# A change to a kernel

A Trainium2 kernel in raw Bass. Each change is traced through the code before it is run; then its result is given, and at the end why.

## The inputs

From the reference program:

~~~python
kernel_name = 'mk_dlrm_tower_d1_rec_r8_9a1bc7'
~~~

The reference program's inputs, by name, type and shape:

~~~text
dense_ctx: float32 [1024, 16]
ids: int32 [1024, 32]
tbl_0: float32 [125000, 16]
tbl_1: float32 [12500, 16]
tbl_2: float32 [125000, 16]
tbl_3: float32 [1000, 16]
tbl_4: float32 [1250, 16]
tbl_5: float32 [1250, 16]
tbl_6: float32 [1000, 16]
tbl_7: float32 [12500, 16]
tbl_8: float32 [12500, 16]
tbl_9: float32 [125000, 16]
tbl_10: float32 [12500, 16]
tbl_11: float32 [1250, 16]
tbl_12: float32 [12500, 16]
tbl_13: float32 [12500, 16]
tbl_14: float32 [125000, 16]
tbl_15: float32 [125000, 16]
tbl_16: float32 [1250, 16]
tbl_17: float32 [1000, 16]
tbl_18: float32 [12500, 16]
tbl_19: float32 [12500, 16]
tbl_20: float32 [12500, 16]
tbl_21: float32 [125000, 16]
tbl_22: float32 [1000, 16]
tbl_23: float32 [1000, 16]
tbl_24: float32 [125000, 16]
tbl_25: float32 [125000, 16]
tbl_26: float32 [1000, 16]
tbl_27: float32 [1000, 16]
tbl_28: float32 [1000, 16]
tbl_29: float32 [125000, 16]
tbl_30: float32 [1250, 16]
tbl_31: float32 [1000, 16]
W_top1: float32 [208, 512]
b_top1: float32 [512]
W_top2: float32 [512, 256]
b_top2: float32 [256]
W_top3: float32 [256, 1]
L0_rec_W0: float32 [32, 32, 64]
L0_rec_W1: float32 [32, 64, 64]
L0_rec_W2: float32 [32, 64, 64]
~~~

## The kernel

This version passes the check below.

~~~python
from contextlib import ExitStack
import concourse.bass as bass
from concourse import mybir
F32 = mybir.dt.float32
BF16 = mybir.dt.bfloat16
I32 = mybir.dt.int32
ALU = mybir.AluOpType
ACT = mybir.ActivationFunctionType
AXX = mybir.AxisListType.X
P = 128
BATCH, FIELDS, DIM, UNITS = 1024, 32, 16, 64
QUADS = 4
PAIRS = 16
JS = BATCH // PAIRS // QUADS
GCOLS = JS * DIM
COLS = QUADS * GCOLS
HALF = COLS // 2
ROWS = HALF // DIM
SUMS = 5
SQ = 2 * SUMS
TS, SS = FIELDS // 4, UNITS // 32
RING = 4
BANKS = 4
GATHERED = 16 * JS
REPLICATED = 16 * 4
STACKED = 16 * QUADS
LOOPS = (PAIRS - 2) // 2
MLP1, MLP2 = 512, 256
def cin_tower(nc, ids, base, table, pick, w0_ab, w0, w1, w2, dense, wt1, bt1, wt2, bt2, wt3, out):
    ctx = ExitStack()
    with ctx:
        def sb(name, shape, dt=F32):
            return ctx.enter_context(nc.sbuf_tensor(name, shape, dt))
        def sem(name):
            return ctx.enter_context(nc.semaphore(name))
        ids_sb = sb("ids_sb", [P, BATCH // QUADS], I32)
        base_sb = sb("base_sb", [P, 1], I32)
        rows_sb = sb("rows_sb", [P, BATCH // QUADS], I32)
        emb = [sb(f"emb{b}", [P, GCOLS]) for b in range(2)]
        rest = sb("rest", [P, GCOLS])
        split = sb("split", [P, 3, GCOLS], BF16)
        stack = [sb(f"stack{b}", [3 * FIELDS, COLS], BF16) for b in range(2)]
        xrep = [sb(f"xrep{b}", [P, TS, COLS]) for b in range(2)]
        x_dram = nc.dram_tensor("x_scratch", (2, FIELDS, COLS), F32, kind="Internal").ap()
        pick_sb = sb("pick_sb", [3 * FIELDS, SUMS * P], BF16)
        w0_sb = sb("w0_sb", [P, SUMS, UNITS])
        w1_sb = sb("w1_sb", [P, TS, SS, UNITS])
        w2_sb = sb("w2_sb", [P, TS, SS, UNITS])
        squares = sb("squares", [P, SUMS, COLS])
        prod = [sb(f"prod{r}", [P, SS, COLS]) for r in range(RING)]
        y = [sb(f"y{n}", [P, HALF]) for n in range(3)]
        yrep1 = sb("yrep1", [P, SS, COLS])
        yrep2 = [sb(f"yrep2_{b}", [P, SS, COLS]) for b in range(2)]
        zt = sb("zt", [P, 3, PAIRS * ROWS])
        pick_f = prod[0][0:3 * FIELDS, 0, 0:SUMS * P]
        w0_a = prod[1][:, 0, 0:4 * UNITS]
        w0_b = prod[1][:, 0, 4 * UNITS:8 * UNITS]
        w0_diag = prod[1][0:FIELDS, 1, 0:UNITS]
        w0_rsum = prod[1][0:FIELDS, 1, UNITS:2 * UNITS]
        w0_csum = prod[1][0:FIELDS, 1, 2 * UNITS:3 * UNITS]
        w0_rows = prod[2][0:FIELDS, :, :].rearrange("m s n -> m (s n)")
        w0_cols = prod[3][0:FIELDS, :, :].rearrange("m s n -> m (s n)")
        wt1_sb = sb("wt1_sb", [P, 3, MLP1])
        wtd_sb = sb("wtd_sb", [DIM, MLP1])
        wt2_sb = sb("wt2_sb", [P, MLP1 // P, MLP2])
        wt3_sb = sb("wt3_sb", [P, MLP2 // P])
        bt1_sb = sb("bt1_sb", [P, MLP1 // P])
        bt2_sb = sb("bt2_sb", [P, MLP2 // P])
        dense_sb = sb("dense_sb", [DIM, 2, PAIRS * ROWS])
        h1 = xrep[0][:, 0:4, :].rearrange("p k (c n) -> p k c n", c=2)
        h2 = xrep[1][:, 0:2, :].rearrange("p k (c n) -> p k c n", c=2)
        score = yrep1[0:1, 0, :]
        acc = [ctx.enter_context(nc.psum_tensor(f"acc{n}", [P, HALF], F32)) for n in range(3)]
        sums = [ctx.enter_context(nc.psum_tensor(f"sums{n}", [P, HALF], F32)) for n in range(BANKS)]
        ids_in = sem("ids_in")
        rows_ready = sem("rows_ready")
        gathered = [sem(f"gathered{b}") for b in range(2)]
        split_step = sem("split_step")
        stack_in = [sem(f"stack_in{b}") for b in range(2)]
        x_stored = [sem(f"x_stored{b}") for b in range(2)]
        xrep_in = [[sem(f"xrep_in{b}_{t}") for t in range(TS)] for b in range(2)]
        pick_in = sem("pick_in")
        pick_ready = sem("pick_ready")
        w0_in = sem("w0_in")
        w0_step = sem("w0_step")
        w12_in = sem("w12_in")
        mlp_in = sem("mlp_in")
        sums_ready = sem("sums_ready")
        squared = sem("squared")
        layer0_done = sem("layer0_done")
        relued = [sem(f"relued{n}") for n in range(3)]
        reduced = [sem(f"reduced{n}") for n in range(3)]
        yrep1_in = sem("yrep1_in")
        yrep2_in = [sem(f"yrep2_in{b}") for b in range(2)]
        prod_ready = sem("prod_ready")
        prod_used = sem("prod_used")
        h1_done = sem("h1_done")
        h1_ready = sem("h1_ready")
        h2_done = sem("h2_done")
        h2_ready = sem("h2_ready")
        y_done = sem("y_done")
        y_ready = sem("y_ready")
        out_stored = sem("out_stored")
        def uses(half, par, ahead):
            return half + (par + ahead) // 2 + 1
        block = ctx.enter_context(nc.Block())
        @block.gpsimd
        def _(pool):
            pool.wait_ge(ids_in, 32)
            nc.gpsimd.tensor_tensor(rows_sb[:], ids_sb[:], base_sb[:].to_broadcast([P, BATCH // QUADS]),
                                    ALU.add).then_inc(rows_ready, 1)
            pool.wait_ge(rows_ready, 1)
            for p in range(PAIRS):
                par = p % 2
                if p >= 2:
                    pool.wait_ge(x_stored[par], 16 * (p // 2))
                    pool.wait_ge(split_step, 4 * (p - 1))
                for j in range(JS):
                    nc.gpsimd.indirect_dma_start(
                        emb[par][:, j * DIM:j * DIM + DIM], None, table,
                        bass.IndirectOffsetOnAxis(ap=rows_sb[:, JS * p + j:JS * p + j + 1], axis=0),
                    ).then_inc(gathered[par], 16)
                now = emb[par][:]
                pool.wait_ge(gathered[par], GATHERED * (p // 2 + 1))
                if p >= 1:
                    pool.wait_ge(stack_in[1 - par], STACKED * ((p + 1) // 2))
                nc.gpsimd.tensor_copy(split[:, 0, :], now).then_inc(split_step, 1)
                pool.wait_ge(split_step, 4 * p + 1)
                nc.gpsimd.tensor_tensor(rest[:], now, split[:, 0, :], ALU.subtract).then_inc(split_step, 1)
                pool.wait_ge(split_step, 4 * p + 2)
                nc.gpsimd.tensor_copy(split[:, 1, :], rest[:]).then_inc(split_step, 1)
                pool.wait_ge(split_step, 4 * p + 3)
                nc.gpsimd.tensor_tensor(split[:, 2, :], rest[:], split[:, 1, :], ALU.subtract).then_inc(split_step, 1)
        @block.sync
        def _(sp):
            def store_x(p, par, half):
                sp.wait_ge(gathered[par], GATHERED * (half + 1))
                sp.dma_start(x_dram[par].rearrange("m (q x) -> q m x", q=QUADS), emb[par][:]
                             ).then_inc(x_stored[par], 16)
            def load_stack(p, par, half):
                sp.wait_ge(split_step, 4 * p + 4)
                for q in range(QUADS):
                    sp.dma_start(stack[par][:, GCOLS * q:GCOLS * q + GCOLS],
                                 split[FIELDS * q:FIELDS * q + FIELDS, :, :]).then_inc(stack_in[par], 16)
            def load_xrep(p, par, half, before):
                sp.wait_ge(x_stored[par], 16 * (half + 1))
                sp.nop(nofuse=True)
                for t in range(TS):
                    if before is not None:
                        sp.wait_ge(prod_ready, before + t + 1)
                    src = x_dram[par:par + 1, 4 * t:4 * t + 4, :].to_broadcast([32, 4, COLS])
                    sp.dma_start(xrep[par][:, t, :], src).then_inc(xrep_in[par][t], 16)
            sp.dma_start(ids_sb[:], ids).then_inc(ids_in, 16)
            sp.dma_start(base_sb[:], base).then_inc(ids_in, 16)
            sp.dma_start(w0_a, w0_ab[:, 0, :]).then_inc(w0_in, 16)
            sp.dma_start(w0_b, w0_ab[:, 1, :]).then_inc(w0_in, 16)
            sp.dma_start(w0_diag, bass.AP(w0.tensor, w0.offset, [[(FIELDS + 1) * UNITS, FIELDS], [1, UNITS]])
                         ).then_inc(w0_in, 16)
            sp.dma_start(w0_rows, w0.rearrange("m h k -> m (h k)")).then_inc(w0_in, 16)
            sp.dma_start(w0_cols.rearrange("h (m k) -> h m k", k=UNITS), w0.rearrange("m h k -> h m k")
                         ).then_inc(w0_in, 16)
            store_x(0, 0, 0)
            load_stack(0, 0, 0)
            load_xrep(0, 0, 0, None)
            store_x(1, 1, 0)
            load_stack(1, 1, 0)
            load_xrep(1, 1, 0, None)
            sp.wait_ge(prod_ready, TS)
            store_x(2, 0, 1)
            load_stack(2, 0, 1)
            with sp.Fori(0, LOOPS - 1) as i:
                for par in (1, 0):
                    p = 2 * i + 2 - par
                    half = i + 1 - par
                    load_xrep(p + 1, 1 - par, half + par, 16 * p)
                    store_x(p + 2, par, half + 1)
                    load_stack(p + 2, par, half + 1)
            p = PAIRS - 3
            load_xrep(p + 1, 0, p // 2 + 1, 16 * p)
            store_x(p + 2, 1, p // 2 + 1)
            load_stack(p + 2, 1, p // 2 + 1)
            p = PAIRS - 2
            load_xrep(p + 1, 1, p // 2, 16 * p)
            sp.wait_ge(y_ready, 1)
            sp.dma_start(out, score).then_inc(out_stored, 16)
            sp.wait_ge(out_stored, 16)
        @block.scalar
        def _(act):
            def replicate(dst, src, arrived):
                pitch = src.ap[0][0]
                for s in range(SS):
                    for c in range(2):
                        act.dma_start(dst[:, s, HALF * c:HALF * c + HALF],
                                      bass.AP(src.tensor, src.offset + (UNITS * c + 32 * s) * pitch,
                                              [[pitch, 32], [0, 4], [1, HALF]])).then_inc(arrived, 16)
            def squares_of(p, par):
                if not (isinstance(p, int) and p < 1):
                    act.wait_ge(layer0_done, p)
                for i in range(SQ):
                    k, c = i // 2, i % 2
                    n = P if k < SUMS - 1 else FIELDS
                    act.wait_ge(sums_ready, SQ * p + i + 1)
                    nc.scalar.activation(squares[0:n, k, HALF * c:HALF * c + HALF],
                                         sums[(SQ * par + i) % BANKS][0:n, :], ACT.Square).then_inc(squared, 1)
            def relu0(p):
                act.wait_ge(layer0_done, p + 1)
                if not (isinstance(p, int) and p < 1):
                    act.wait_ge(reduced[0], p)
                    act.wait_ge(yrep1_in, REPLICATED * p)
                nc.scalar.activation(y[0][:], acc[0][:], ACT.Relu).then_inc(relued[0], 1)
                act.wait_ge(relued[0], p + 1)
                if not (isinstance(p, int) and p < 1):
                    act.wait_ge(prod_ready, 16 * (p - 1) if not (isinstance(p, int) and p == 1) else TS)
                replicate(yrep1, y[0][:], yrep1_in)
            def relu1(p, par, half):
                act.wait_ge(prod_used, 16 * p if not (isinstance(p, int) and p < 1) else TS)
                if not (isinstance(p, int) and p < 1):
                    act.wait_ge(reduced[1], p)
                    act.wait_ge(yrep2_in[1 - par], REPLICATED * uses(half, par, -1))
                nc.scalar.activation(y[1][:], acc[1][:], ACT.Relu).then_inc(relued[1], 1)
                act.wait_ge(relued[1], p + 1)
                if not (isinstance(p, int) and p < 2):
                    act.wait_ge(prod_ready, 16 * p - 8)
                replicate(yrep2[par], y[1][:], yrep2_in[par])
            def relu2(p, used):
                act.wait_ge(prod_used, used)
                if not (isinstance(p, int) and p < 1):
                    act.wait_ge(reduced[2], p)
                nc.scalar.activation(y[2][:], acc[2][:], ACT.Relu).then_inc(relued[2], 1)
            act.dma_start(pick_f, pick).then_inc(pick_in, 16)
            act.dma_start(w1_sb[:].rearrange("p t s k -> p (t s k)"), w1).then_inc(w12_in, 16)
            act.dma_start(w2_sb[:].rearrange("p t s k -> p (t s k)"), w2).then_inc(w12_in, 16)
            for c in range(2):
                act.dma_start(wt1_sb[UNITS * c:UNITS * c + UNITS],
                              wt1[0:3 * UNITS].rearrange("(l k) n -> k l n", k=UNITS)).then_inc(mlp_in, 16)
            act.dma_start(wtd_sb[:], wt1[3 * UNITS:3 * UNITS + DIM]).then_inc(mlp_in, 16)
            act.dma_start(wt2_sb[:], wt2.rearrange("(t p) n -> p t n", p=P)).then_inc(mlp_in, 16)
            act.dma_start(wt3_sb[:], wt3).then_inc(mlp_in, 16)
            act.dma_start(bt1_sb[:], bt1).then_inc(mlp_in, 16)
            act.dma_start(bt2_sb[:], bt2).then_inc(mlp_in, 16)
            act.dma_start(dense_sb[:].rearrange("f c n -> f (c n)"), dense).then_inc(mlp_in, 16)
            squares_of(0, 0)
            relu0(0)
            squares_of(1, 1)
            relu1(0, 0, 0)
            relu0(1)
            with act.Fori(0, LOOPS) as i:
                for par in (1, 0):
                    p = 2 * i + 2 - par
                    half = i + 1 - par
                    squares_of(p + 1, 1 - par)
                    relu1(p, par, half)
                    relu0(p + 1)
                    relu2(p - 1, 16 * p + 8)
            last = PAIRS - 1
            relu1(last, 1, last // 2)
            relu2(last - 1, 16 * last + 8)
            relu2(last, 16 * last + 16)
            act.wait_ge(mlp_in, 16 * 8)
            for m in range(MLP1 // P):
                for c in range(2):
                    act.wait_ge(h1_done, 2 * m + c + 1)
                    nc.scalar.activation(h1[:, m, c, :], (acc + sums)[(2 * m + c) % 6][:], ACT.Relu,
                                         bias=bt1_sb[:, m:m + 1]).then_inc(h1_ready, 1)
            for m in range(MLP2 // P):
                for c in range(2):
                    act.wait_ge(h2_done, 2 * m + c + 1)
                    nc.scalar.activation(h2[:, m, c, :], (acc + sums)[(2 + 2 * m + c) % 6][:], ACT.Relu,
                                         bias=bt2_sb[:, m:m + 1]).then_inc(h2_ready, 1)
            act.wait_ge(y_done, 1)
            for c in range(2):
                last_copy = nc.scalar.copy(score[:, HALF * c:HALF * c + HALF], acc[c][0:1, :])
            last_copy.then_inc(y_ready, 1)
        @block.vector
        def _(dve):
            def products(at, t, xr, yr):
                if not (isinstance(at, int) and at < RING):
                    dve.wait_ge(prod_used, at - RING + 1)
                nc.vector.tensor_tensor(prod[t % RING][:], xr[:, t:t + 1, :].to_broadcast([P, SS, COLS]), yr[:],
                                        ALU.mult).then_inc(prod_ready, 1)
            def reduce_d(n, p):
                dve.wait_ge(relued[n], p + 1)
                nc.vector.tensor_reduce(zt[:, n, bass.ds(p * ROWS, ROWS)],
                                        y[n][:].rearrange("p (r d) -> p r d", d=DIM), AXX,
                                        ALU.add).then_inc(reduced[n], 1)
            def layer1(p, par, half, at, y2=True):
                dve.wait_ge(yrep1_in, REPLICATED * (p + 1))
                for t in range(TS):
                    dve.wait_ge(xrep_in[par][t], 16 * (half + 1))
                    products(at + t, t, xrep[par], yrep1)
                    if t == 2 and y2:
                        reduce_d(2, p - 2)
            def layer2(p, par, half, at, y1, y0):
                dve.wait_ge(yrep2_in[par], REPLICATED * (half + 1))
                for t in range(TS):
                    products(at + t, t, xrep[par], yrep2[par])
                    if t == 1 and y1 is not None:
                        reduce_d(1, y1)
                    if t == 5 and y0 is not None:
                        reduce_d(0, y0)
            dve.wait_ge(pick_in, 16)
            nc.vector.tensor_copy(pick_sb[:], pick_f).then_inc(pick_ready, 1)
            dve.wait_ge(w0_in, 16 * 5)
            pairs_w = w0_sb[:, 0:4, :].rearrange("p u k -> p (u k)")
            diag_w = w0_sb[0:FIELDS, 4, :]
            nc.vector.tensor_tensor(w0_a, w0_a, w0_b, ALU.add).then_inc(w0_step, 1)
            nc.vector.tensor_reduce(w0_rsum, w0_rows.rearrange("m (h k) -> m k h", k=UNITS), AXX,
                                    ALU.add).then_inc(w0_step, 1)
            nc.vector.tensor_reduce(w0_csum, w0_cols.rearrange("h (m k) -> h k m", k=UNITS), AXX,
                                    ALU.add).then_inc(w0_step, 1)
            dve.wait_ge(w0_step, 3)
            nc.vector.tensor_scalar_mul(pairs_w, w0_a, 0.5).then_inc(w0_step, 1)
            nc.vector.tensor_tensor(w0_rsum, w0_rsum, w0_csum, ALU.add).then_inc(w0_step, 1)
            dve.wait_ge(w0_step, 5)
            nc.vector.tensor_scalar_mul(w0_sb[96:128, 3, :], w0_sb[96:128, 3, :], 0.5).then_inc(w0_step, 1)
            nc.vector.tensor_scalar_mul(w0_rsum, w0_rsum, -0.5).then_inc(w0_step, 1)
            dve.wait_ge(w0_step, 7)
            nc.vector.scalar_tensor_tensor(out=diag_w, in0=w0_diag, scalar=2.0, in1=w0_rsum, op0=ALU.mult,
                                           op1=ALU.add).then_inc(w0_step, 1)
            dve.wait_ge(w0_step, 8)
            reduce_d(0, 0)
            layer1(0, 0, 0, 0, y2=False)
            reduce_d(1, 0)
            reduce_d(0, 1)
            layer1(1, 1, 0, TS, y2=False)
            layer2(0, 0, 0, 2 * TS, 1, 2)
            layer1(2, 0, 1, 3 * TS)
            layer2(1, 1, 0, 4 * TS, 2, 3)
            with dve.Fori(1, LOOPS) as i:
                for par in (1, 0):
                    p = 2 * i + 2 - par
                    half = i + 1 - par
                    layer1(p, par, half, 16 * p - 8)
                    layer2(p - 1, 1 - par, half + par - 1, 16 * p, p, p + 1)
            last = PAIRS - 1
            layer1(last, 1, last // 2, 16 * last - 8)
            layer2(last - 1, 0, last // 2, 16 * last, last, None)
            dve.wait_ge(yrep2_in[1], REPLICATED * (last // 2 + 1))
            for t in range(TS):
                products(16 * last + 8 + t, t, xrep[1], yrep2[1])
                if t == 2:
                    reduce_d(2, last - 1)
            reduce_d(2, last)
        @block.tensor
        def _(pe):
            def pair_sums(p, par, k):
                for c in range(2):
                    i = 2 * k + c
                    if not (isinstance(p, int) and SQ * p + i < BANKS):
                        pe.wait_ge(squared, SQ * p + i - BANKS + 1)
                    n = P if k < SUMS - 1 else FIELDS
                    nc.tensor.matmul(sums[(SQ * par + i) % BANKS][0:n, :], pick_sb[:, P * k:P * k + n],
                                     stack[par][:, HALF * c:HALF * c + HALF], start=True,
                                     stop=True).then_inc(sums_ready, 1)
            def layer0(p, k):
                if k == 0 and not (isinstance(p, int) and p < 1):
                    pe.wait_ge(relued[0], p)
                pe.wait_ge(squared, SQ * p + 2 * k + 2)
                n = P if k < SUMS - 1 else FIELDS
                for c in range(2):
                    mm = nc.tensor.matmul(acc[0][UNITS * c:UNITS * c + UNITS, :], w0_sb[0:n, k, :],
                                          squares[0:n, k, HALF * c:HALF * c + HALF], start=(k == 0),
                                          stop=(k == SUMS - 1))
                if k == SUMS - 1:
                    mm.then_inc(layer0_done, 1)
            def contract(at, t, w, to):
                pe.wait_ge(prod_ready, at + t + 1)
                for s in range(SS):
                    for c in range(2):
                        mm = nc.tensor.matmul(to[UNITS * c:UNITS * c + UNITS, :], w[:, t, s, :],
                                              prod[t % RING][:, s, HALF * c:HALF * c + HALF],
                                              start=(t == 0 and s == 0), stop=(t == TS - 1 and s == SS - 1))
                    if s == SS - 1:
                        mm.then_inc(prod_used, 1)
            def layer1(p, at, par_next):
                if not (isinstance(p, int) and p < 1):
                    pe.wait_ge(relued[1], p)
                for t in range(TS):
                    contract(at, t, w1_sb, acc[1])
                    if t == 0 and par_next is not None:
                        pe.wait_ge(stack_in[par_next[0]], STACKED * par_next[1])
                    if t < SUMS and par_next is not None:
                        pair_sums(p + 1, par_next[0], t)
            def layer2(p, at, next_pair):
                if not (isinstance(p, int) and p < 1):
                    pe.wait_ge(relued[2], p)
                for t in range(TS):
                    contract(at, t, w2_sb, acc[2])
                    if next_pair is not None:
                        for k in ((0, 1), (2, 3), (4,))[t] if t < 3 else ():
                            layer0(next_pair, k)
            pe.wait_ge(pick_ready, 1)
            pe.wait_ge(stack_in[0], STACKED)
            pe.wait_ge(w0_step, 8)
            for k in range(SUMS):
                pair_sums(0, 0, k)
                if k:
                    layer0(0, k - 1)
            layer0(0, SUMS - 1)
            pe.wait_ge(w12_in, 32)
            layer1(0, 0, (1, 1))
            for k in range(SUMS):
                layer0(1, k)
            layer1(1, TS, (0, 2))
            layer2(0, 2 * TS, 2)
            layer1(2, 3 * TS, (1, 2))
            layer2(1, 4 * TS, 3)
            with pe.Fori(1, LOOPS) as i:
                for par in (1, 0):
                    p = 2 * i + 2 - par
                    half = i + 1 - par
                    layer1(p, 16 * p - 8, (1 - par, uses(half, par, 1)))
                    layer2(p - 1, 16 * p, p + 1)
            last = PAIRS - 1
            layer1(last, 16 * last - 8, None)
            layer2(last - 1, 16 * last, None)
            layer2(last, 16 * last + 8, None)
            banks = acc + sums
            pe.wait_ge(mlp_in, 16 * 8)
            pe.wait_ge(relued[2], PAIRS)
            for n in range(3):
                pe.wait_ge(reduced[n], PAIRS)
            for m in range(MLP1 // P):
                for n in range(4):
                    for c in range(2):
                        i = 2 * m + c
                        if n == 0 and i >= 6:
                            pe.wait_ge(h1_ready, i - 5)
                        lhs = wt1_sb[UNITS * c:UNITS * c + UNITS, n] if n < 3 else wtd_sb[:]
                        rhs = zt[UNITS * c:UNITS * c + UNITS, n, :] if n < 3 else dense_sb[:, c, :]
                        mm = nc.tensor.matmul(banks[i % 6][:], lhs[:, P * m:P * m + P], rhs, start=(n == 0),
                                              stop=(n == 3))
                        if n == 3:
                            mm.then_inc(h1_done, 1)
            for m in range(MLP2 // P):
                for c in range(2):
                    i = 2 * m + c
                    pe.wait_ge(h1_ready, 7 + c)
                    for k in range(MLP1 // P):
                        mm = nc.tensor.matmul(banks[(2 + i) % 6][:], wt2_sb[:, k, P * m:P * m + P], h1[:, k, c, :],
                                              start=(k == 0), stop=(k == MLP1 // P - 1))
                    mm.then_inc(h2_done, 1)
            pe.wait_ge(h2_ready, 4)
            for c in range(2):
                for k in range(MLP2 // P):
                    mm = nc.tensor.matmul(acc[c][0:1, :], wt3_sb[:, k:k + 1], h2[:, k, c, :], start=(k == 0),
                                          stop=(k == MLP2 // P - 1))
            mm.then_inc(y_done, 1)
def kernel(**inputs):
    import numpy as np
    import concourse.bacc as bacc
    from concourse.bass_utils import run_bass_kernel_spmd
    x = {k: np.asarray(v) for k, v in inputs.items()}
    tables = [x[f"tbl_{f}"] for f in range(FIELDS)]
    starts = np.cumsum([0] + [t.shape[0] for t in tables[:-1]]).astype(np.int32)
    pick = np.zeros((FIELDS, 3, SUMS, P), np.float32)
    m = np.arange(FIELDS)
    first, second = [], []
    for u in range(4):
        for i in range(4):
            h = (m + 4 * u + i + 1) % FIELDS
            pick[m, :, u, FIELDS * i + m] = 1.0
            pick[h, :, u, FIELDS * i + m] = 1.0
            first.append(m)
            second.append(h)
    pick[m, :, 4, m] = 1.0
    first, second = np.concatenate(first), np.concatenate(second)
    w0 = x["L0_rec_W0"]
    w0_ab = np.stack([w0[first, second], w0[second, first]]).reshape(2, 4, P, UNITS).transpose(2, 0, 1, 3)
    def product_weights(w):
        return w.reshape(TS, 4, SS, 32, UNITS).transpose(3, 1, 0, 2, 4).reshape(P, TS * SS * UNITS)
    arrays = {
        "ids": x["ids"].reshape(BATCH // QUADS, P).T,
        "base": np.tile(starts, QUADS).reshape(P, 1),
        "table": np.concatenate(tables, axis=0),
        "pick": pick.reshape(3 * FIELDS, SUMS * P),
        "w0_ab": w0_ab.reshape(P, 2, 4 * UNITS),
        "w0": w0,
        "w1": product_weights(x["L0_rec_W1"]),
        "w2": product_weights(x["L0_rec_W2"]),
        "dense": x["dense_ctx"].reshape(PAIRS, JS, 2, 2, DIM).transpose(4, 2, 0, 3, 1).reshape(DIM, BATCH),
        "wt1": x["W_top1"],
        "bt1": x["b_top1"].reshape(MLP1 // P, P).T,
        "wt2": x["W_top2"],
        "bt2": x["b_top2"].reshape(MLP2 // P, P).T,
        "wt3": x["W_top3"].reshape(MLP2 // P, P).T,
    }
    arrays = {k: np.ascontiguousarray(v) for k, v in arrays.items()}
    nc = bacc.Bacc("TRN2", target_bir_lowering=False, num_devices=1)
    args = [nc.dram_tensor(f"in_{k}", v.shape, mybir.dt.from_np(v.dtype), kind="ExternalInput").ap()
            for k, v in arrays.items()]
    out = nc.dram_tensor("out_score", (1, BATCH), F32, kind="ExternalOutput").ap()
    cin_tower(nc, *args, out)
    got = run_bass_kernel_spmd(nc, [{f"in_{k}": v for k, v in arrays.items()}], core_ids=[0]).results[0]["out_score"]
    return got.reshape(2, PAIRS, 2, JS).transpose(1, 3, 0, 2).reshape(BATCH, 1)
~~~

## The check

Each version is built for the chip and then run in the instruction-level simulator with its race detector on. The run must end, and the outputs must be finite and agree with the reference within bounds. A version can fail by a data race, a semaphore race, a deadlock, NaN or inf, wrong values, a read of memory that it has not written, or a refusal by the build. The simulator fills memory that was never written with NaN and refuses most reads of bytes that still belong to an earlier tile.

## Change 1, to the kernel above

~~~diff
--- before.py
+++ after.py
@@ -20,12 +20,13 @@
 SQ = 2 * SUMS
 TS, SS = FIELDS // 4, UNITS // 32
 RING = 4
-BANKS = 4
+BANKS = 2
 GATHERED = 16 * JS
 REPLICATED = 16 * 4
 STACKED = 16 * QUADS
 LOOPS = (PAIRS - 2) // 2
 MLP1, MLP2 = 512, 256
+GROUP = 2 * BATCH // PAIRS
 def cin_tower(nc, ids, base, table, pick, w0_ab, w0, w1, w2, dense, wt1, bt1, wt2, bt2, wt3, out):
     ctx = ExitStack()
     with ctx:
@@ -36,10 +37,8 @@
         ids_sb = sb("ids_sb", [P, BATCH // QUADS], I32)
         base_sb = sb("base_sb", [P, 1], I32)
         rows_sb = sb("rows_sb", [P, BATCH // QUADS], I32)
-        emb = [sb(f"emb{b}", [P, GCOLS]) for b in range(2)]
-        rest = sb("rest", [P, GCOLS])
-        split = sb("split", [P, 3, GCOLS], BF16)
-        stack = [sb(f"stack{b}", [3 * FIELDS, COLS], BF16) for b in range(2)]
+        emb = [sb(f"emb{b}", [P, 3, GCOLS]) for b in range(2)]
+        stack = [sb(f"stack{b}", [3 * FIELDS, COLS]) for b in range(2)]
         xrep = [sb(f"xrep{b}", [P, TS, COLS]) for b in range(2)]
         x_dram = nc.dram_tensor("x_scratch", (2, FIELDS, COLS), F32, kind="Internal").ap()
         pick_sb = sb("pick_sb", [3 * FIELDS, SUMS * P], BF16)
@@ -51,7 +50,7 @@
         y = [sb(f"y{n}", [P, HALF]) for n in range(3)]
         yrep1 = sb("yrep1", [P, SS, COLS])
         yrep2 = [sb(f"yrep2_{b}", [P, SS, COLS]) for b in range(2)]
-        zt = sb("zt", [P, 3, PAIRS * ROWS])
+        zt = sb("zt", [P, 3, PAIRS, ROWS])
         pick_f = prod[0][0:3 * FIELDS, 0, 0:SUMS * P]
         w0_a = prod[1][:, 0, 0:4 * UNITS]
         w0_b = prod[1][:, 0, 4 * UNITS:8 * UNITS]
@@ -60,21 +59,24 @@
         w0_csum = prod[1][0:FIELDS, 1, 2 * UNITS:3 * UNITS]
         w0_rows = prod[2][0:FIELDS, :, :].rearrange("m s n -> m (s n)")
         w0_cols = prod[3][0:FIELDS, :, :].rearrange("m s n -> m (s n)")
-        wt1_sb = sb("wt1_sb", [P, 3, MLP1])
-        wtd_sb = sb("wtd_sb", [DIM, MLP1])
+        wt1_sb = sb("wt1_sb", [P, 2, MLP1])
         wt2_sb = sb("wt2_sb", [P, MLP1 // P, MLP2])
         wt3_sb = sb("wt3_sb", [P, MLP2 // P])
         bt1_sb = sb("bt1_sb", [P, MLP1 // P])
         bt2_sb = sb("bt2_sb", [P, MLP2 // P])
-        dense_sb = sb("dense_sb", [DIM, 2, PAIRS * ROWS])
-        h1 = xrep[0][:, 0:4, :].rearrange("p k (c n) -> p k c n", c=2)
-        h2 = xrep[1][:, 0:2, :].rearrange("p k (c n) -> p k c n", c=2)
-        score = yrep1[0:1, 0, :]
+        feat = sb("feat", [P, 2, GROUP])
+        h1 = sb("h1", [P, MLP1 // P, GROUP])
+        h2 = sb("h2", [P, MLP2 // P, GROUP])
+        score = sb("score", [1, BATCH])
         acc = [ctx.enter_context(nc.psum_tensor(f"acc{n}", [P, HALF], F32)) for n in range(3)]
         sums = [ctx.enter_context(nc.psum_tensor(f"sums{n}", [P, HALF], F32)) for n in range(BANKS)]
+        h1_acc = ctx.enter_context(nc.psum_tensor("h1_acc", [P, MLP1 // P, GROUP], F32))
+        h2_acc = ctx.enter_context(nc.psum_tensor("h2_acc", [P, 4, GROUP], F32))
+        score_acc = ctx.enter_context(nc.psum_tensor("score_acc", [P, 4, GROUP], F32))
         ids_in = sem("ids_in")
         rows_ready = sem("rows_ready")
         gathered = [sem(f"gathered{b}") for b in range(2)]
+        split_first = sem("split_first")
         split_step = sem("split_step")
         stack_in = [sem(f"stack_in{b}") for b in range(2)]
         x_stored = [sem(f"x_stored{b}") for b in range(2)]
@@ -94,15 +96,18 @@
         yrep2_in = [sem(f"yrep2_in{b}") for b in range(2)]
         prod_ready = sem("prod_ready")
         prod_used = sem("prod_used")
+        feat_in = sem("feat_in")
         h1_done = sem("h1_done")
         h1_ready = sem("h1_ready")
         h2_done = sem("h2_done")
         h2_ready = sem("h2_ready")
-        y_done = sem("y_done")
-        y_ready = sem("y_ready")
+        score_done = sem("score_done")
+        score_ready = sem("score_ready")
         out_stored = sem("out_stored")
         def uses(half, par, ahead):
             return half + (par + ahead) // 2 + 1
+        def upper(x):
+            return x.bitcast(BF16)[:, 1::2]
         block = ctx.enter_context(nc.Block())
         @block.gpsimd
         def _(pool):
@@ -114,34 +119,33 @@
                 par = p % 2
                 if p >= 2:
                     pool.wait_ge(x_stored[par], 16 * (p // 2))
-                    pool.wait_ge(split_step, 4 * (p - 1))
+                    pool.wait_ge(stack_in[par], STACKED * (p // 2))
                 for j in range(JS):
                     nc.gpsimd.indirect_dma_start(
-                        emb[par][:, j * DIM:j * DIM + DIM], None, table,
+                        emb[par][:, 0, j * DIM:j * DIM + DIM], None, table,
                         bass.IndirectOffsetOnAxis(ap=rows_sb[:, JS * p + j:JS * p + j + 1], axis=0),
                     ).then_inc(gathered[par], 16)
-                now = emb[par][:]
-                pool.wait_ge(gathered[par], GATHERED * (p // 2 + 1))
                 if p >= 1:
-                    pool.wait_ge(stack_in[1 - par], STACKED * ((p + 1) // 2))
-                nc.gpsimd.tensor_copy(split[:, 0, :], now).then_inc(split_step, 1)
-                pool.wait_ge(split_step, 4 * p + 1)
-                nc.gpsimd.tensor_tensor(rest[:], now, split[:, 0, :], ALU.subtract).then_inc(split_step, 1)
-                pool.wait_ge(split_step, 4 * p + 2)
-                nc.gpsimd.tensor_copy(split[:, 1, :], rest[:]).then_inc(split_step, 1)
-                pool.wait_ge(split_step, 4 * p + 3)
-                nc.gpsimd.tensor_tensor(split[:, 2, :], rest[:], split[:, 1, :], ALU.subtract).then_inc(split_step, 1)
+                    pool.wait_ge(gathered[par], GATHERED * (p // 2 + 1))
+                    for part in range(2):
+                        if part == 1:
+                            pool.wait_ge(split_step, 2 * p - 1)
+                        nc.gpsimd.tensor_tensor(emb[par][:, part + 1, :], emb[par][:, part, :],
+                                                upper(emb[par][:, part, :]), ALU.subtract).then_inc(split_step, 1)
         @block.sync
         def _(sp):
             def store_x(p, par, half):
                 sp.wait_ge(gathered[par], GATHERED * (half + 1))
-                sp.dma_start(x_dram[par].rearrange("m (q x) -> q m x", q=QUADS), emb[par][:]
+                sp.dma_start(x_dram[par].rearrange("m (q x) -> q m x", q=QUADS), emb[par][:, 0, :]
                              ).then_inc(x_stored[par], 16)
             def load_stack(p, par, half):
-                sp.wait_ge(split_step, 4 * p + 4)
+                if isinstance(p, int) and p < 1:
+                    sp.wait_ge(split_first, 2)
+                else:
+                    sp.wait_ge(split_step, 2 * p)
                 for q in range(QUADS):
                     sp.dma_start(stack[par][:, GCOLS * q:GCOLS * q + GCOLS],
-                                 split[FIELDS * q:FIELDS * q + FIELDS, :, :]).then_inc(stack_in[par], 16)
+                                 emb[par][FIELDS * q:FIELDS * q + FIELDS, :, :]).then_inc(stack_in[par], 16)
             def load_xrep(p, par, half, before):
                 sp.wait_ge(x_stored[par], 16 * (half + 1))
                 sp.nop(nofuse=True)
@@ -150,6 +154,25 @@
                         sp.wait_ge(prod_ready, before + t + 1)
                     src = x_dram[par:par + 1, 4 * t:4 * t + 4, :].to_broadcast([32, 4, COLS])
                     sp.dma_start(xrep[par][:, t, :], src).then_inc(xrep_in[par][t], 16)
+            def load_z01(g):
+                for n in range(2):
+                    for c in range(2):
+                        sp.dma_start(feat[UNITS * n:UNITS * n + UNITS, 0, :].rearrange(
+                            "k (p c r) -> k c p r", p=2, c=2)[:, c],
+                            zt[UNITS * c:UNITS * c + UNITS, n, bass.ds(2 * g, 2), :]).then_inc(feat_in, 16)
+            def load_z2(g):
+                for c in range(2):
+                    sp.dma_start(feat[0:UNITS, 1, :].rearrange("k (p c r) -> k c p r", p=2, c=2)[:, c],
+                                 zt[UNITS * c:UNITS * c + UNITS, 2, bass.ds(2 * g, 2), :]).then_inc(feat_in, 16)
+                sp.dma_start(feat[UNITS:UNITS + DIM, 1, :], dense[:, bass.ds(g * GROUP, GROUP)]).then_inc(feat_in, 16)
+            def load_features(g):
+                sp.wait_ge(reduced[2], 2 * g + 2)
+                sp.nop(nofuse=True)
+                if not (isinstance(g, int) and g < 1):
+                    sp.wait_ge(h1_done, g)
+                    sp.nop(nofuse=True)
+                load_z01(g)
+                load_z2(g)
             sp.dma_start(ids_sb[:], ids).then_inc(ids_in, 16)
             sp.dma_start(base_sb[:], base).then_inc(ids_in, 16)
             sp.dma_start(w0_a, w0_ab[:, 0, :]).then_inc(w0_in, 16)
@@ -168,21 +191,35 @@
             sp.wait_ge(prod_ready, TS)
             store_x(2, 0, 1)
             load_stack(2, 0, 1)
-            with sp.Fori(0, LOOPS - 1) as i:
+            for p in (1, 2):
+                load_xrep(p + 1, 1 - p % 2, (p + 1) // 2, 16 * p)
+                store_x(p + 2, p % 2, p // 2 + 1)
+                load_stack(p + 2, p % 2, p // 2 + 1)
+            with sp.Fori(1, LOOPS - 1) as i:
                 for par in (1, 0):
                     p = 2 * i + 2 - par
                     half = i + 1 - par
                     load_xrep(p + 1, 1 - par, half + par, 16 * p)
                     store_x(p + 2, par, half + 1)
                     load_stack(p + 2, par, half + 1)
+                    if par == 1:
+                        load_features(i - 1)
             p = PAIRS - 3
             load_xrep(p + 1, 0, p // 2 + 1, 16 * p)
             store_x(p + 2, 1, p // 2 + 1)
             load_stack(p + 2, 1, p // 2 + 1)
+            load_features(PAIRS // 2 - 3)
             p = PAIRS - 2
             load_xrep(p + 1, 1, p // 2, 16 * p)
-            sp.wait_ge(y_ready, 1)
-            sp.dma_start(out, score).then_inc(out_stored, 16)
+            load_features(PAIRS // 2 - 2)
+            g = PAIRS // 2 - 1
+            sp.wait_ge(reduced[1], PAIRS)
+            sp.wait_ge(h1_done, g)
+            load_z01(g)
+            sp.wait_ge(reduced[2], PAIRS)
+            load_z2(g)
+            sp.wait_ge(score_ready, PAIRS // 2)
+            sp.dma_start(out, score[:]).then_inc(out_stored, 16)
             sp.wait_ge(out_stored, 16)
         @block.scalar
         def _(act):
@@ -227,50 +264,67 @@
                 if not (isinstance(p, int) and p < 1):
                     act.wait_ge(reduced[2], p)
                 nc.scalar.activation(y[2][:], acc[2][:], ACT.Relu).then_inc(relued[2], 1)
+            def rectify_h1(g):
+                act.wait_ge(h1_done, g + 1)
+                if not (isinstance(g, int) and g < 1):
+                    act.wait_ge(h2_done, g)
+                for m in range(MLP1 // P):
+                    nc.scalar.activation(h1[:, m, :], h1_acc[:, m, :], ACT.Relu,
+                                         bias=bt1_sb[:, m:m + 1]).then_inc(h1_ready, 1)
+            def rectify_h2(g):
+                act.wait_ge(h2_done, g + 1)
+                if not (isinstance(g, int) and g < 1):
+                    act.wait_ge(score_done, g)
+                for m in range(MLP2 // P):
+                    nc.scalar.activation(h2[:, m, :], h2_acc[:, m, :], ACT.Relu,
+                                         bias=bt2_sb[:, m:m + 1]).then_inc(h2_ready, 1)
+            def keep_score(g):
+                act.wait_ge(score_done, g + 1)
+                nc.scalar.copy(score[:, bass.ds(g * GROUP, GROUP)], score_acc[0:1, 0, :]).then_inc(score_ready, 1)
             act.dma_start(pick_f, pick).then_inc(pick_in, 16)
             act.dma_start(w1_sb[:].rearrange("p t s k -> p (t s k)"), w1).then_inc(w12_in, 16)
             act.dma_start(w2_sb[:].rearrange("p t s k -> p (t s k)"), w2).then_inc(w12_in, 16)
-            for c in range(2):
-                act.dma_start(wt1_sb[UNITS * c:UNITS * c + UNITS],
-                              wt1[0:3 * UNITS].rearrange("(l k) n -> k l n", k=UNITS)).then_inc(mlp_in, 16)
-            act.dma_start(wtd_sb[:], wt1[3 * UNITS:3 * UNITS + DIM]).then_inc(mlp_in, 16)
+            act.dma_start(wt1_sb[:, 0, :], wt1[0:P]).then_inc(mlp_in, 16)
+            act.dma_start(wt1_sb[0:UNITS + DIM, 1, :], wt1[P:P + UNITS + DIM]).then_inc(mlp_in, 16)
             act.dma_start(wt2_sb[:], wt2.rearrange("(t p) n -> p t n", p=P)).then_inc(mlp_in, 16)
             act.dma_start(wt3_sb[:], wt3).then_inc(mlp_in, 16)
             act.dma_start(bt1_sb[:], bt1).then_inc(mlp_in, 16)
             act.dma_start(bt2_sb[:], bt2).then_inc(mlp_in, 16)
-            act.dma_start(dense_sb[:].rearrange("f c n -> f (c n)"), dense).then_inc(mlp_in, 16)
             squares_of(0, 0)
             relu0(0)
             squares_of(1, 1)
             relu1(0, 0, 0)
             relu0(1)
-            with act.Fori(0, LOOPS) as i:
+            for p in (1, 2):
+                squares_of(p + 1, 1 - p % 2)
+                relu1(p, p % 2, p // 2)
+                relu0(p + 1)
+                relu2(p - 1, 16 * p + 8)
+            act.wait_ge(mlp_in, 16 * 6)
+            with act.Fori(1, LOOPS) as i:
                 for par in (1, 0):
                     p = 2 * i + 2 - par
                     half = i + 1 - par
                     squares_of(p + 1, 1 - par)
+                    if par == 0:
+                        rectify_h1(i - 1)
                     relu1(p, par, half)
                     relu0(p + 1)
+                    if par == 0:
+                        rectify_h2(i - 1)
+                        keep_score(i - 1)
                     relu2(p - 1, 16 * p + 8)
             last = PAIRS - 1
+            g = PAIRS // 2 - 2
             relu1(last, 1, last // 2)
+            rectify_h1(g)
+            rectify_h2(g)
+            keep_score(g)
             relu2(last - 1, 16 * last + 8)
             relu2(last, 16 * last + 16)
-            act.wait_ge(mlp_in, 16 * 8)
-            for m in range(MLP1 // P):
-                for c in range(2):
-                    act.wait_ge(h1_done, 2 * m + c + 1)
-                    nc.scalar.activation(h1[:, m, c, :], (acc + sums)[(2 * m + c) % 6][:], ACT.Relu,
-                                         bias=bt1_sb[:, m:m + 1]).then_inc(h1_ready, 1)
-            for m in range(MLP2 // P):
-                for c in range(2):
-                    act.wait_ge(h2_done, 2 * m + c + 1)
-                    nc.scalar.activation(h2[:, m, c, :], (acc + sums)[(2 + 2 * m + c) % 6][:], ACT.Relu,
-                                         bias=bt2_sb[:, m:m + 1]).then_inc(h2_ready, 1)
-            act.wait_ge(y_done, 1)
-            for c in range(2):
-                last_copy = nc.scalar.copy(score[:, HALF * c:HALF * c + HALF], acc[c][0:1, :])
-            last_copy.then_inc(y_ready, 1)
+            rectify_h1(g + 1)
+            rectify_h2(g + 1)
+            keep_score(g + 1)
         @block.vector
         def _(dve):
             def products(at, t, xr, yr):
@@ -280,7 +334,7 @@
                                         ALU.mult).then_inc(prod_ready, 1)
             def reduce_d(n, p):
                 dve.wait_ge(relued[n], p + 1)
-                nc.vector.tensor_reduce(zt[:, n, bass.ds(p * ROWS, ROWS)],
+                nc.vector.tensor_reduce(zt[:, n, bass.ds(p, 1), :].rearrange("u o r -> u (o r)"),
                                         y[n][:].rearrange("p (r d) -> p r d", d=DIM), AXX,
                                         ALU.add).then_inc(reduced[n], 1)
             def layer1(p, par, half, at, y2=True):
@@ -318,6 +372,13 @@
             nc.vector.scalar_tensor_tensor(out=diag_w, in0=w0_diag, scalar=2.0, in1=w0_rsum, op0=ALU.mult,
                                            op1=ALU.add).then_inc(w0_step, 1)
             dve.wait_ge(w0_step, 8)
+            for part in range(2):
+                if part == 0:
+                    dve.wait_ge(gathered[0], GATHERED)
+                else:
+                    dve.wait_ge(split_first, 1)
+                nc.vector.tensor_tensor(emb[0][:, part + 1, :], emb[0][:, part, :], upper(emb[0][:, part, :]),
+                                        ALU.subtract).then_inc(split_first, 1)
             reduce_d(0, 0)
             layer1(0, 0, 0, 0, y2=False)
             reduce_d(1, 0)
@@ -350,7 +411,7 @@
                         pe.wait_ge(squared, SQ * p + i - BANKS + 1)
                     n = P if k < SUMS - 1 else FIELDS
                     nc.tensor.matmul(sums[(SQ * par + i) % BANKS][0:n, :], pick_sb[:, P * k:P * k + n],
-                                     stack[par][:, HALF * c:HALF * c + HALF], start=True,
+                                     upper(stack[par][:, HALF * c:HALF * c + HALF]), start=True,
                                      stop=True).then_inc(sums_ready, 1)
             def layer0(p, k):
                 if k == 0 and not (isinstance(p, int) and p < 1):
@@ -372,7 +433,29 @@
                                               start=(t == 0 and s == 0), stop=(t == TS - 1 and s == SS - 1))
                     if s == SS - 1:
                         mm.then_inc(prod_used, 1)
-            def layer1(p, at, par_next):
+            def hidden1(g):
+                pe.wait_ge(feat_in, 16 * 7 * (g + 1))
+                for m in range(MLP1 // P):
+                    for k, n in ((0, P), (1, UNITS + DIM)):
+                        mm = nc.tensor.matmul(h1_acc[:, m, :], wt1_sb[0:n, k, P * m:P * m + P], feat[0:n, k, :],
+                                              start=(k == 0), stop=(k == 1))
+                mm.then_inc(h1_done, 1)
+            def hidden2(g):
+                pe.wait_ge(h1_ready, MLP1 // P * (g + 1))
+                for m in range(MLP2 // P):
+                    for k in range(MLP1 // P):
+                        mm = nc.tensor.matmul(h2_acc[:, m, :], wt2_sb[:, k, P * m:P * m + P], h1[:, k, :],
+                                              start=(k == 0), stop=(k == MLP1 // P - 1))
+                mm.then_inc(h2_done, 1)
+            def scores(g):
+                pe.wait_ge(h2_ready, MLP2 // P * (g + 1))
+                if not (isinstance(g, int) and g < 1):
+                    pe.wait_ge(score_ready, g)
+                for k in range(MLP2 // P):
+                    mm = nc.tensor.matmul(score_acc[0:1, 0, :], wt3_sb[:, k:k + 1], h2[:, k, :], start=(k == 0),
+                                          stop=(k == MLP2 // P - 1))
+                mm.then_inc(score_done, 1)
+            def layer1(p, at, par_next, group=None):
                 if not (isinstance(p, int) and p < 1):
                     pe.wait_ge(relued[1], p)
                 for t in range(TS):
@@ -381,7 +464,9 @@
                         pe.wait_ge(stack_in[par_next[0]], STACKED * par_next[1])
                     if t < SUMS and par_next is not None:
                         pair_sums(p + 1, par_next[0], t)
-            def layer2(p, at, next_pair):
+                    if t == 5 and group is not None:
+                        hidden1(group)
+            def layer2(p, at, next_pair, group=None):
                 if not (isinstance(p, int) and p < 1):
                     pe.wait_ge(relued[2], p)
                 for t in range(TS):
@@ -389,6 +474,10 @@
                     if next_pair is not None:
                         for k in ((0, 1), (2, 3), (4,))[t] if t < 3 else ():
                             layer0(next_pair, k)
+                    if t == 3 and group is not None:
+                        hidden2(group)
+                    if t == 5 and group is not None:
+                        scores(group)
             pe.wait_ge(pick_ready, 1)
             pe.wait_ge(stack_in[0], STACKED)
             pe.wait_ge(w0_step, 8)
@@ -405,47 +494,21 @@
             layer2(0, 2 * TS, 2)
             layer1(2, 3 * TS, (1, 2))
             layer2(1, 4 * TS, 3)
+            pe.wait_ge(mlp_in, 16 * 6)
             with pe.Fori(1, LOOPS) as i:
                 for par in (1, 0):
                     p = 2 * i + 2 - par
                     half = i + 1 - par
-                    layer1(p, 16 * p - 8, (1 - par, uses(half, par, 1)))
-                    layer2(p - 1, 16 * p, p + 1)
+                    group = i - 1 if par == 0 else None
+                    layer1(p, 16 * p - 8, (1 - par, uses(half, par, 1)), group)
+                    layer2(p - 1, 16 * p, p + 1, group)
             last = PAIRS - 1
-            layer1(last, 16 * last - 8, None)
-            layer2(last - 1, 16 * last, None)
+            layer1(last, 16 * last - 8, None, last // 2 - 1)
+            layer2(last - 1, 16 * last, None, last // 2 - 1)
             layer2(last, 16 * last + 8, None)
-            banks = acc + sums
-            pe.wait_ge(mlp_in, 16 * 8)
-            pe.wait_ge(relued[2], PAIRS)
-            for n in range(3):
-                pe.wait_ge(reduced[n], PAIRS)
-            for m in range(MLP1 // P):
-                for n in range(4):
-                    for c in range(2):
-                        i = 2 * m + c
-                        if n == 0 and i >= 6:
-                            pe.wait_ge(h1_ready, i - 5)
-                        lhs = wt1_sb[UNITS * c:UNITS * c + UNITS, n] if n < 3 else wtd_sb[:]
-                        rhs = zt[UNITS * c:UNITS * c + UNITS, n, :] if n < 3 else dense_sb[:, c, :]
-                        mm = nc.tensor.matmul(banks[i % 6][:], lhs[:, P * m:P * m + P], rhs, start=(n == 0),
-                                              stop=(n == 3))
-                        if n == 3:
-                            mm.then_inc(h1_done, 1)
-            for m in range(MLP2 // P):
-                for c in range(2):
-                    i = 2 * m + c
-                    pe.wait_ge(h1_ready, 7 + c)
-                    for k in range(MLP1 // P):
-                        mm = nc.tensor.matmul(banks[(2 + i) % 6][:], wt2_sb[:, k, P * m:P * m + P], h1[:, k, c, :],
-                                              start=(k == 0), stop=(k == MLP1 // P - 1))
-                    mm.then_inc(h2_done, 1)
-            pe.wait_ge(h2_ready, 4)
-            for c in range(2):
-                for k in range(MLP2 // P):
-                    mm = nc.tensor.matmul(acc[c][0:1, :], wt3_sb[:, k:k + 1], h2[:, k, c, :], start=(k == 0),
-                                          stop=(k == MLP2 // P - 1))
-            mm.then_inc(y_done, 1)
+            hidden1(last // 2)
+            hidden2(last // 2)
+            scores(last // 2)
 def kernel(**inputs):
     import numpy as np
     import concourse.bacc as bacc
@@ -478,7 +541,7 @@
         "w0": w0,
         "w1": product_weights(x["L0_rec_W1"]),
         "w2": product_weights(x["L0_rec_W2"]),
-        "dense": x["dense_ctx"].reshape(PAIRS, JS, 2, 2, DIM).transpose(4, 2, 0, 3, 1).reshape(DIM, BATCH),
+        "dense": x["dense_ctx"].reshape(PAIRS, JS, QUADS, DIM).transpose(3, 0, 2, 1).reshape(DIM, BATCH),
         "wt1": x["W_top1"],
         "bt1": x["b_top1"].reshape(MLP1 // P, P).T,
         "wt2": x["W_top2"],
@@ -492,4 +555,4 @@
     out = nc.dram_tensor("out_score", (1, BATCH), F32, kind="ExternalOutput").ap()
     cin_tower(nc, *args, out)
     got = run_bass_kernel_spmd(nc, [{f"in_{k}": v for k, v in arrays.items()}], core_ids=[0]).results[0]["out_score"]
-    return got.reshape(2, PAIRS, 2, JS).transpose(1, 3, 0, 2).reshape(BATCH, 1)
+    return got.reshape(PAIRS, QUADS, JS).transpose(0, 2, 1).reshape(BATCH, 1)
~~~

### Trace

1. The diff, in order.
 - Constants: `BANKS` 4 to 2, new `GROUP` = 128.
 - `emb` becomes [128,3,256] fp32. `rest` and `split` go. `stack` becomes fp32.
 - `zt` is [128,3,16,32]. `wt1_sb` is [128,2,512]. `wtd_sb` and `dense_sb` go; `feat` arrives; `h1`, `h2`, `score` get own tensors.
 - PSUM: `h1_acc`, `h2_acc`, `score_acc`.
 - Semaphores: `split_first`, `feat_in`, `score_done`, `score_ready`. Helper `upper`.
 - Pool: no split for pair 0, two subtractions per later pair. DVE: pair 0's split.
 - SP: stack loads from `emb`, feature loads, pairs 1 and 2 peeled.
 - ACT and PE: the MLP runs per group of two pairs inside the loops.
 - Host: `dense` and the output permutation.

2. Space. SBUF bytes per partition: ids/base/rows 2052, emb 6144, stack 8192, xrep 65536, pick 1280, w0 1280, w1+w2 8192, squares 20480, prod 32768, y 6144, yrep1 8192, yrep2 16384, zt 6144, wt1 4096, wt2 4096, small 32, feat 1024, h1 2048, h2 1024, score 4096. The sum is 199204, against about 212992 usable by the Trainium skill's SBUF page. PSUM: 3 + 2 + 3 tensors of 2048 bytes each fill exactly eight banks.

3. Does `upper` keep the values? `x.bitcast(BF16)[:, 1::2]` takes the high half of each word, a truncation to 8 significant bits. Of 24 bits, the first residual holds at most 16 and the second at most 8. The third part's high half is then exact, so three bf16 parts sum to x. `upper(stack[...])` gives 512 elements with element step 2, at odd 2-byte starts, which the element-alignment rule allows. The stack rows are 3m+part, matching `pick` of shape (FIELDS, 3, ...).

4. Split counts. Pair 0: DVE waits `gathered[0]` 256, increments `split_first` to 1, waits 1, then reaches 2; SP waits 2. Pair 1 on Pool: part 0 gives 1, wait 2p-1 = 1, part 1 gives 2; SP waits 2. Pair 2: 3, wait 3, 4; SP waits 4. Pair 15: 29, 30; SP waits 30.
 Can a gather overwrite `emb[0]` early? Pair 2 waits `x_stored[0]` 16 and `stack_in[0]` 64; the latter follows both DVE subtractions and the stack reads. That also keeps pair 2's increments away from the DVE wait on `gathered[0]`. Closed.

5. Stack reuse. `load_stack(2)` follows `sp.wait_ge(prod_ready, TS)`. Product 7 needs `prod_used` 4, so PE is past `pair_sums(0)`. `load_stack(3)` follows `prod_ready` 24, while `pair_sums(1)` lies in `layer1(0)`. Closed.

6. Two sums banks. The index is (10*par+i)%2 = i%2, equal to the global parity. `pair_sums` waits `SQ * p + i - BANKS + 1`: for i=2 of pair 0 this is 1, the square that read bank 0. For pair 1, i=2 needs squared 11, so `squares_of(1)`. ACT reaches it after `relu0(0)`, which needs only `layer0(0)`, issued earlier on PE. In the loop, `squares_of(p+1)` precedes `rectify_h1` and `relu1(p)`, so PE's t=0..4 can finish. No cycle.

7. Peeled trips. ACT p=1: `relu1(1,1,0)` now skips its `prod_ready` wait since p<2 is an int. It guards `yrep2[1]`, whose first writer this is, so no reader exists. `relu0(2)` waits 16, ending `layer1(1)`'s use of `yrep1`. p=2 gives half 1, as before. SP p=1: `load_xrep(2,0,1,16)`, `store_x(3,1,1)`; p=2: `load_xrep(3,1,1,32)`, `store_x(4,0,2)`. These equal the old trip 0.

8. Feature loads. SP loop i=1..5 loads groups 0..4, then 5, 6, 7 follow. Group i-1 waits `reduced[2]` 2i; `reduce_d(2, 2i-1)` is in DVE `layer1(2i+1)` at t=2. The level 0 and 1 reductions of those pairs are earlier in DVE's strict FIFO. The preceding `load_xrep(2i+2)` waits for products 16(2i+1)+8, later still, so the wait adds no cycle.
 Last group: `reduced[1]` 16 covers level 1, and `reduce_d(0,15)` was issued in `layer2(13)`, before it. `reduced[2]` 16 then guards `load_z2`.
 `feat` reuse waits `h1_done` g. Each group issues 4+3 DMAs, 112 increments, equal to `16 * 7 * (g + 1)`.

9. Are bytes placed properly? A group column is pair*64 + c*32 + r, with r=(q low, j), so pair*64+q*16+j. `dense` is transposed to (dim, pair, q, j), the same. Batch is 64*pair+4*j+q, and the output's `transpose(0, 2, 1)` restores it. Feature rows 0..127 match `wt1[0:P]`; rows 128..207 match `feat[0:80,1]`. Rows 80..127 are never read because of `UNITS + DIM`.

10. MLP handshakes, middle trip i=3, p=8, g=2. PE `hidden1(2)` at t=5 waits feat_in 336. ACT then waits `h1_done` 3 and `h2_done` 2 and raises `h1_ready` to 12. PE `hidden2(2)` at t=3 of `layer2(7)` waits 12. ACT passes `relu1(8)` and `relu0(9)` first; the latter needs `layer0(9)`, issued at t=0..2. `rectify_h2` follows, then `scores(2)` at t=5 waits `h2_ready` 6.
 DVE's `reduce_d(0, 9)` comes after product 5, so PE's t=5 is fed. No cycle.
 May `hidden1(g)` overwrite a bank being read? PE has already waited `h1_ready` 4g in `hidden2(g-1)`; `scores(g-1)` similarly covers `h2_acc`, and `score_ready` g covers `score_acc`. `h1` waits `h2_done`, `h2` waits `score_done`.

11. Several accumulation groups share `h1_acc`. Each m runs start and stop before the next m starts, so a bank-wide clear of bits hurts no open group by the PSUM page of the Trainium skill.

12. Last trips. PE `layer1(15)` waits for group 6's features at t=5. SP needs `reduced[2]` 14, at DVE t=2, needing `relu2(13)`, already ahead on ACT. ACT `relu1(15)` follows `prod_used` 240; then rectify_h1(6), rectify_h2(6), keep_score(6) match PE `layer2(14)`. `relu2(14)` at 248 and `relu2(15)` at 256 follow. Group 7 closes with `score_ready` 8. `mlp_in` counts six DMAs, 96, as waited.

13. The first trip with i=1 makes waits of value 0 (`h1_done`, `h2_done`, `score_done`, `score_ready`), which are met at once. The builder's handling of `bitcast` on a sliced access pattern and its register budget are not printed.

14. No fault stands. The riskiest new access is the SP read of `zt` into `feat`, closed by `sp.wait_ge(reduced[2], 2 * g + 2)` with DVE order and `h1_done` g. The forecast is a pass, the residue being unseen builder limits.

Verdict before the run: it passes the check (chance of passing: 86 in 100).

### Result

The version passed the check.

## Why change 1 passed

A near version failed with a semaphore race:

~~~text
SemaphoreRace: Pool (I-152) increments semaphore 104:split_step from 2 to 3 and is not ordered after DVE (I-1680)'s wait for it >= 1, which can be met by DVE (I-1678) (incremented it to 1) and also by this update: on hardware the wait may pass after either.
~~~

From that version to this one:

~~~diff
--- before.py
+++ after.py
@@ -77,4 +77,5 @@
         rows_ready = sem("rows_ready")
         gathered = [sem(f"gathered{b}") for b in range(2)]
+        split_first = sem("split_first")
         split_step = sem("split_step")
         stack_in = [sem(f"stack_in{b}") for b in range(2)]
@@ -129,5 +130,5 @@
                     for part in range(2):
                         if part == 1:
-                            pool.wait_ge(split_step, 2 * p + 1)
+                            pool.wait_ge(split_step, 2 * p - 1)
                         nc.gpsimd.tensor_tensor(emb[par][:, part + 1, :], emb[par][:, part, :],
                                                 upper(emb[par][:, part, :]), ALU.subtract).then_inc(split_step, 1)
@@ -139,5 +140,8 @@
                              ).then_inc(x_stored[par], 16)
             def load_stack(p, par, half):
-                sp.wait_ge(split_step, 2 * p + 2)
+                if isinstance(p, int) and p < 1:
+                    sp.wait_ge(split_first, 2)
+                else:
+                    sp.wait_ge(split_step, 2 * p)
                 for q in range(QUADS):
                     sp.dma_start(stack[par][:, GCOLS * q:GCOLS * q + GCOLS],
@@ -315,7 +319,7 @@
             relu1(last, 1, last // 2)
             rectify_h1(g)
-            relu2(last - 1, 16 * last + 8)
             rectify_h2(g)
             keep_score(g)
+            relu2(last - 1, 16 * last + 8)
             relu2(last, 16 * last + 16)
             rectify_h1(g + 1)
@@ -373,7 +377,7 @@
                     dve.wait_ge(gathered[0], GATHERED)
                 else:
-                    dve.wait_ge(split_step, 1)
+                    dve.wait_ge(split_first, 1)
                 nc.vector.tensor_tensor(emb[0][:, part + 1, :], emb[0][:, part, :], upper(emb[0][:, part, :]),
-                                        ALU.subtract).then_inc(split_step, 1)
+                                        ALU.subtract).then_inc(split_first, 1)
             reduce_d(0, 0)
             layer1(0, 0, 0, 0, y2=False)
~~~

The fragile place is pair 0's split on DVE, running beside Pool's split of pair 1. Pool's `if p >= 1:` branch waits only `gathered[1]` before its first subtraction; the `stack_in` guard begins at `p >= 2`. So nothing orders pair 1's increments after DVE's two.

The near version counted both engines on `split_step`. Its message shows this: Pool I-152 moves the count from 2 to 3, DVE I-1680 waits for at least 1, and either DVE I-1678 or Pool can satisfy that wait. If Pool came first, the part 1 subtraction could read `emb[0][:, 1, :]` before the part 0 subtraction had written it. That consequence was not run.

Here DVE increments and waits on `split_first` alone: `dve.wait_ge(split_first, 1)` can be met only by its own first subtraction, and SP waits `split_first` at 2. Pool alone increments `split_step`, so its waits become `2 * p - 1`, and SP's become `2 * p`: 1 and 2 for pair 1, 29 and 30 for pair 15.

The diff also moves `relu2(last - 1, 16 * last + 8)` behind `rectify_h2(g)` and `keep_score(g)`, which is a separate repair that the message does not report. By the code, the near order would deadlock: that `relu2` waits for `prod_used` 248, PE stops at 246 in `scores(6)` for `h2_ready` 14, and only the later `rectify_h2(6)` raises it. No run of that order alone is shown.

The deciding rule comes from the message: an update that can also meet a wait must be ordered after it, or after the increments that the wait counts. The earlier passing kernel did every split on Pool, with each `split_step` increment in one chain of waits, so it had no second producer.

On a chip. No chip run of this version is shown, and a pass in the simulator leaves that open.

The trace in hindsight. The forecast was right. Step 4 decided it: it counted `split_first` to 2 on DVE and `split_step` to 30 on Pool, with the matching SP waits. It did not say that Pool's pair 1 is unordered with DVE's pair 0, which is why two semaphores are needed, and step 14 ranked the `zt` read as riskiest instead. Step 13 left `bitcast` on a sliced operand and the register budget open; the pass settles both for the build and simulator only.

To carry over. When part of a stage moves to a second engine that runs unordered beside the first, check that each wait on the stage's semaphore can be met only by the producer it names, or that each engine counts on its own semaphore with its thresholds recounted.
